# A change to a kernel

A Trainium2 kernel in raw Bass. Each change is traced through the code before it is run; then its result is given, and at the end why.

## The inputs

The reference program's inputs, by name, type and shape:

~~~text
x: float32 [8, 256, 512]
pos_BxS: int32 [8, 256]
cond_2048: float32 [8, 512]
mask_1x1xSxS_ff0: float32 [1, 1, 256, 256]
L0_cond_ln1_w: float32 [512]
L0_cond_ln1_tw: float32 [512, 512]
L0_cond_ln2_w: float32 [512]
L0_cond_ln2_tw: float32 [512, 512]
L0_cond_Wq: float32 [512, 512]
L0_cond_Wk: float32 [64, 512]
L0_cond_Wv: float32 [64, 512]
L0_cond_Wo: float32 [512, 512]
L0_cond_Wg: float32 [2048, 512]
L0_cond_Wu: float32 [2048, 512]
L0_cond_Wd: float32 [512, 2048]
L1_cond_Wqkv: float32 [1536, 512]
L1_cond_q_bias: float32 [512]
L1_cond_v_bias: float32 [512]
L1_cond_scale_mul_log: float32 [1, 16, 1, 1]
L1_cond_Wproj: float32 [512, 512]
L1_cond_bproj: float32 [512]
L1_cond_Wada: float32 [3072, 512]
L1_cond_bada: float32 [3072]
L1_cond_Wfc1: float32 [2048, 512]
L1_cond_bfc1: float32 [2048]
L1_cond_Wfc2: float32 [512, 2048]
L1_cond_bfc2: float32 [512]
L2_cond_W_ada: float32 [1024, 512]
L2_cond_b_ada: float32 [1024]
L2_cond_Wq: float32 [512, 512]
L2_cond_Wkd: float32 [128, 512]
L2_cond_Wku: float32 [128, 128]
L2_cond_Wvu: float32 [128, 128]
L2_cond_Wo: float32 [512, 512]
L3_cond_W1: float32 [8, 64, 256]
L3_cond_b1: float32 [8, 256]
L3_cond_W2: float32 [8, 256, 64]
L3_cond_b2: float32 [8, 64]
L3_cond_emb_W: float32 [512, 1024]
L3_cond_emb_b: float32 [1024]
L3_cond_ln_g: float32 [512]
L3_cond_ln_b: float32 [512]
L3_cond_out_W: float32 [512, 512]
L3_cond_out_b: float32 [512]
~~~

## The kernel

This version passes the check below. Parts that the changes do not touch are left out, as marked.

~~~python
import math
from contextlib import ExitStack
import concourse.bass as bass
import numpy as np
from concourse import mybir
F32 = mybir.dt.float32
F32R = mybir.dt.float32r
I32 = mybir.dt.int32
ACT = mybir.ActivationFunctionType
ALU = mybir.AluOpType
AX = mybir.AxisListType.X
TOK = 2048
NB = 4
ADA_TILES = 48
COLS = {}
def _cols():
    at = 0
    for name, n in (("ln1_w", 4), ("ln2_w", 4), ("bada1", 24), ("bproj", 4), ("q_bias", 4), ("bfc1", 16),
                    ("bfc2", 4), ("bada2", 8), ("emb_b", 8), ("ln_g", 4), ("ln_b", 4), ("out_b", 4),
                    ("b1", 16), ("b2", 4), ("sml", 4), ("invf", 1), ("head", 4)):
        COLS[name] = at
        at += n
    return at
NCOL = _cols()
UNIT = 2048
class Queue:
    def __init__(self, sem):
        self.sem, self.n, self.items, self.seen = sem, 0, [], {}
    def wait(self, *tokens):
        for t in tokens:
            if t is None:
                continue
            if isinstance(t, list):
                self.wait(*t)
                continue
            sem, value = t
            if self.seen.get(id(sem), 0) < value:
                self.seen[id(sem)] = value
                self.items.append((None, sem, value))
    def __call__(self, fn, *tokens):
        self.wait(*tokens)
        self.n += 1
        self.items.append((fn, self.sem, 1))
        return (self.sem, self.n)
    def quiet(self, fn, *tokens):
        self.wait(*tokens)
        self.items.append((fn, None, 0))
    def dma(self, fn, sem, count, *tokens):
        self.wait(*tokens)
        self.items.append((fn, sem, 16))
        return (sem, 16 * count)
    def run(self, eng):
        for fn, sem, value in self.items:
            if fn is None:
                eng.wait_ge(sem, value)
            else:
                ins = fn(eng)
                if sem is not None:
                    ins.then_inc(sem, value)
class Ring:
    def __init__(self, bufs):
        self.bufs, self.free, self.at = bufs, [[] for _ in bufs], 0
    def take(self):
        n = len(self.bufs)
        idle = [i for i in range(n) if self.free[(self.at + i) % n] is not None]
        assert idle, "all in use"
        k = (self.at + idle[0]) % n
        self.at = (k + 1) % n
        free, self.free[k] = self.free[k], None
        return k, self.bufs[k], free
def halves(ap):
    return ap.rearrange("p (b s) -> p b s", b=2)
def program(nc, xT, pos, condT, biasd, cols, vbrow, consts, tab2, wpack, adaw, out):
    ctx = ExitStack()
    with ctx:
        def sb(name, shape, dt=F32, st=ctx):
            return st.enter_context(nc.sbuf_tensor(name, shape, dt))
        def sem(name):
            return ctx.enter_context(nc.semaphore(name))
        P, A, D, G, S = (Queue(sem(n)) for n in ("s_pe", "s_act", "s_dve", "s_pool", "s_sp"))
        X = sb("X", [128, 4, TOK])
        W = sb("W", [128, 4, 2, UNIT], F32R)
        ST = sb("ST", [128, 2, 512])
        T = sb("T", [128, 2, 512])
        MEAN = sb("MEAN", [128, 512])
        RSTD = sb("RSTD", [128, 512])
        FB = sb("FB", [128, 3, 512])
        ident = sb("ident", [128, 128])
        ones = sb("ones", [128, 128])
        CV = sb("CV", [128, NCOL])
        ADA = sb("ADA", [128, ADA_TILES, 8])
        CT = sb("CT", [128, 2, 4, 8])
        SM = sb("SM", [128, 4])
        NM = sb("NM", [128, 4, 12])
# ... lines 95 to 97 left out
        banks = [ctx.enter_context(nc.psum_tensor(f"B{i}", [128, 512], F32)) for i in range(8)]
        SP = Ring(banks[0:4])
        TP = DP = Ring(banks[4:8])
        F = Ring([FB[:, i, :] for i in range(3)])
        NMR = Ring([NM[:, i, :] for i in range(4)])
        def col(name, i=0):
            return CV[:, COLS[name] + i:COLS[name] + i + 1]
        s_c, s_x, s_o = sem("s_c"), sem("s_x"), sem("s_o")
        nconst = [0]
        def const(dst, src):
            nconst[0] += 1
            return S.dma(lambda e: e.dma_start(dst, src), s_c, nconst[0])
        const(ident[:, :], consts[0])
        const(CV[:, :], cols)
        T_CONST = const(CT[:, 0, :, :], condT)
# ... lines 113 to 118 left out
        T_ONES = G(lambda e: e.memset(ones[:, :], 1.0))
        T_SILU = A(lambda e: e.activation(CT[:, 1, :, :], CT[:, 0, :, :], ACT.Silu), T_CONST)
# ... lines 121 to 126 left out
        def stage_load(src):
            k, buf, free = stage.take()
            st_n[k] += 1
            return k, buf, S.dma(lambda e: e.dma_start(buf, src), s_st[k], st_n[k], *free)
        def load(u, pieces=4):
            s = u % 4
            for p in range(pieces):
                k, buf, t = stage_load(wpack[:, u * UNIT + 512 * p:u * UNIT + 512 * p + 512])
                hi, lo = (W[:, s, i, 512 * p:512 * p + 512] for i in (0, 1))
                th = G(lambda e, hi=hi, buf=buf: e.tensor_scalar(hi, buf, 1.0, 0.0, ALU.mult, ALU.add), t, wfree[s])
                tl = G(lambda e, hi=hi, lo=lo, buf=buf: e.tensor_tensor(lo, buf, hi.bitcast(F32), ALU.subtract), th)
                stage.free[k] = [tl]
            wready[u] = tl
        def wv(u, off, k, n, c0, c1):
            a = off + k * n
            return tuple(W[:, u % 4, i, a + c0:a + c1] for i in (0, 1))
        ada_tok = {}
        def ada(j):
# ... lines 145 to 165 left out
        def product(bank, parts, x_w_ready, n=512, closes=True):
            P.wait(*x_w_ready)
            last = len(parts) - 1
            for i, (w, x) in enumerate(parts):
                P.quiet(lambda e, w=w, x=x, i=i: e.matmul(bank, w[0], x[0], start=(i == 0), stop=False))
                P.quiet(lambda e, w=w, x=x: e.matmul(bank, w[0], x[1], start=False, stop=False))
                fn = lambda e, w=w, x=x, i=i: e.matmul(bank, w[1], x[0], start=False, stop=(i == last))
                if i < last:
                    P.quiet(fn)
            return P(fn)
        def split(hi, lo, src, ready, ehi=None, elo=None):
            if ehi is A:
                th = A(lambda e: e.activation(hi, src, ACT.Copy), *ready)
            else:
                th = D(lambda e: e.tensor_copy(hi, src), *ready)
            q = elo or D
            tl = q(lambda e: e.tensor_tensor(lo, src, hi.bitcast(F32), ALU.subtract), th, *ready)
            return [th, tl]
        norm_free = {"T0": [], "T1": [], "MEAN": [], "RSTD": [], "R4": []}
        def total(ready):
            k, bank, free = DP.take()
            tp = P(lambda e: e.matmul(bank[:, :], ones[:, :], T[:, 0, :], start=True, stop=True), *ready, *free)
            return k, bank, tp
        def norm_stats(src, ready, centred, eps):
            nf = norm_free
# ... lines 191 to 239 left out
        def norm_final(src, hdst, n, scale_j, shift_j, free, toks, act=None):
            tr, tm = norm_free["stats"]
            for c in range(4):
# ... lines 243 to 269 left out
                yield
        def run(steps):
            for _ in steps:
                pass
        def xs(n):
            return lambda c: X[:, c, 512 * n:512 * n + 512]
        xready = [[xload[n]] for n in range(NB)]
        def attention(L, u0, hfree0, prefetch, hook):
# ... lines 278 to 280 left out
            with st:
                H = sb(f"H_{L}", [128, 2, 4, 512], F32R, st)
                Q = sb(f"Q_{L}", [128, 2, 2, 512], F32R, st)
                KB = sb(f"KB_{L}", [128, 2, 2, nh, 256], F32R, st)
                CX = sb(f"CX_{L}", [128, 2, 4, 512], F32R, st)
                KH = sb(f"KH_{L}", [128, 2, 512], F32R, st)
                V = sb(f"V_{L}", [128, 2, 4, 128], F32, st)
                SS = sb(f"SS_{L}", [128, 3, nh, 256], F32, st)
                PT = sb(f"PT_{L}", [128, 2, 2, nh, 128], F32, st)
                TB = sb(f"TB_{L}", [128, 2, 512], F32, st)
                rotm = sb(f"rotm_{L}", [128, 128], F32, st) if L != 1 else None
                F4 = sb(f"F4_{L}", [128, 512], F32, st) if L == 1 else None
            CK = W[:, (u0 + 1) % 4, :, 1024:1536]
# ... lines 294 to 297 left out
            def nstats(n):
                return norm_stats(xs(n), xready[n], L > 0, eps)
            def nfinal(n):
                for c in range(4):
                    for q in (A, D):
                        q.wait(ada_tok[scale_j + c], ada_tok[shift_j + c] if shift_j is not None else None)
                hready[n] = []
                yield from norm_final(xs(n), lambda c: (H[:, 0, c, :], H[:, 1, c, :]), n, scale_j, shift_j,
                                      list(hfree), hready[n])
            run(nstats(0))
            run(nfinal(0))
            yield
            barrier = [(q.sem, q.n) for q in (P, A, D, G)]
# ... lines 311 to 330 left out
            def trig(n):
                kf, f, ff = F.take()
                npos[0] += 1
                t = S.dma(lambda e: e.dma_start(f.bitcast(I32),
                                                pos[0:1, 512 * n:512 * n + 512].broadcast_to([128, 512])),
                          s_tb, npos[0], *ff)
                kg, g, gf = F.take()
                t = D(lambda e: e.tensor_copy(g, f.bitcast(I32)), t, *gf)
                t = D(lambda e: e.tensor_scalar(g, g, col("invf"), None, ALU.mult), t)
                big = 12582912.0
                t = D(lambda e: e.tensor_scalar(f, g, 1.0 / (2 * math.pi), big, ALU.mult, ALU.add), t)
                t = D(lambda e: e.tensor_scalar(f, f, big, None, ALU.subtract), t)
                for c in TWO_PI:
                    t = D(lambda e, c=c: e.scalar_tensor_tensor(g, f, -c, g, ALU.mult, ALU.add), t)
                t1 = D(lambda e: e.tensor_scalar(f, g, PI, -PI, ALU.min, ALU.max), t)
                ts = A(lambda e: e.activation(TB[:, 1, :], f, ACT.Sin), t1, *tab["free"])
                t = D(lambda e: e.tensor_scalar(g, g, math.pi / 2, None, ALU.add), t)
                t = D(lambda e: e.tensor_scalar(f, g, PI, -2 * math.pi, ALU.is_gt, ALU.mult), t, ts)
                t = D(lambda e: e.tensor_tensor(g, g, f, ALU.add), t)
                t = D(lambda e: e.tensor_scalar(g, g, PI, -PI, ALU.min, ALU.max), t)
                tc = A(lambda e: e.activation(TB[:, 0, :], g, ACT.Sin), t)
                F.free[kf], F.free[kg] = [t, ts], [tc]
                tab["ready"] = [ts, tc]
            qslot = Ring([Q[:, i, :, :] for i in range(2)])
            vslot = Ring([V[:, i, :, :] for i in range(2)])
            kbfree = [[tz], [tz]]
            qr, vr, kr = {}, {}, [None, None]
            khfree, khr = [], [None]
            r16free = [[], []]
            hp = [(H[:, 0, c, :], H[:, 1, c, :]) for c in range(4)]
            def rope(bank, tp, kb):
                kf, f, ff = F.take()
                tf = A(lambda e: e.activation(f, bank[:, :], ACT.Copy), tp, *ff)
                DP.free[kb] = [tf]
                yield
                k2, b2, fr2 = DP.take()
                t2 = P(lambda e: e.matmul(b2[:, :], rotm[:, :], f, start=True, stop=True), tf, *fr2)
                kg, g, gf = F.take()
                if L == 0:
                    cos, sin = halves(TB[:, 0, :]), halves(TB[:, 1, :])
                else:
                    cos, sin = (TB[:, 0, 256 * x:256 * x + 256].unsqueeze(1).broadcast_to([128, 2, 256]) for x in (0, 1))
                td = D(lambda e: e.tensor_tensor(halves(g), halves(b2[:, :]), sin, ALU.mult), t2, *tab["ready"], *gf)
                DP.free[k2] = [td]
                tc = G(lambda e: e.tensor_tensor(halves(f), halves(f), cos, ALU.mult), t2, *tab["ready"])
                t = D(lambda e: e.tensor_tensor(f, f, g, ALU.add), td, tc)
                F.free[kg] = [t]
                tab["free"] = [td, tc]
                yield kf, f, t
            def unit_norm(bank, tp, kb, bias, smc, x):
                kf, f, ff = F.take()
                kg, g, gf = F.take()
                if bias is None:
                    tf = A(lambda e: e.activation(f, bank[:, :], ACT.Copy), tp, *ff)
                    tg = A(lambda e: e.activation(g, bank[:, :], ACT.Square), *gf)
                else:
                    tf = A(lambda e: e.activation(f, bank[:, :], ACT.Identity, bias=bias), tp, *ff)
                    tg = A(lambda e: e.activation(g, bank[:, :], ACT.Square, bias=bias), *gf)
                DP.free[kb] = [tf, tg]
                yield
                k2, b2, fr2 = DP.take()
                P.wait(tg, *fr2)
                for m in range(4):
                    t2 = P(lambda e, m=m: e.matmul(b2[:, 4 * m:4 * m + 4], g[:, 128 * m:128 * m + 128],
                                                   CV[:, COLS["head"]:COLS["head"] + 4], start=True, stop=True))
                r0, r1 = R16[:, x, 0, :], R16[:, x, 1, :]
                td = D(lambda e: e.tensor_scalar(r0, b2[:, 0:16], 1e-24, None, ALU.max), t2, *r16free[x])
                DP.free[k2] = [td]
                tg = G(lambda e: e.tensor_tensor(r1, r0, mhalf[:, :], ALU.pow), td, *r16free[x])
                r16free[x] = [A(lambda e: e.activation(g.rearrange("p (a d) -> p a d", d=32),
                                                       r1.unsqueeze(2).broadcast_to([128, 16, 32]), ACT.Copy), tg, t2)]
                yield
                k3, b3, fr3 = DP.take()
                P.wait(*r16free[x], *fr3)
                for m in range(4):
                    t3 = P(lambda e, m=m: e.matmul(b3[:, 128 * m:128 * m + 128],
                                                   g[:, 128 * m:128 * m + 128], ident[:, :], start=True, stop=True))
                F.free[kg] = [t3]
                t = D(lambda e: e.scalar_tensor_tensor(f, f, smc, b3[:, :], ALU.mult, ALU.mult), t3, tf, T_SM)
                DP.free[k3] = [t]
                yield kf, f, t
            def dense(n, unit, off, ncols, c0, c1):
                kb, bank, free = DP.take()
                tp = product(bank[:, :], [(wv(unit, off, c, ncols, c0, c1), hp[c]) for c in range(4)],
                             [wready[unit], *hready[n], *free])
                return kb, bank, tp
            s_kb = [sem(f"s_kb{L}{i}") for i in range(2)]
            nkb = [0, 0]
            def fill(b):
                for x in range(nh):
                    p = slice(hd * x, hd * x + hd)
                    nkb[b] += 1
                    t = S.dma(lambda e, p=p, x=x: e.dma_start(
                    KB[p, b, :, x, :].bitcast(F32), KH[p, :, 256 * b:256 * b + 256].bitcast(F32)),
                              s_kb[b], nkb[b], *kbfree[b], *khr[0])
                kr[b] = [t]
                khfree.append(t)
            def piece_q(n, t):
                kb, bank, tp = dense(n, u0, 0, 512, 128 * t, 128 * t + 128)
                if L == 1:
                    un = unit_norm(bank, tp, kb, col("q_bias", t), SM[:, t:t + 1], 0)
                    next(un)
                    yield
                    next(un)
                    yield
                    kf, f, tq = next(un)
                else:
                    ro = rope(bank, tp, kb)
                    next(ro)
                    yield
                    kf, f, tq = next(ro)
                ks, q, qf = qslot.take()
                tk = split(q[:, 0, :], q[:, 1, :], f, [tq, *qf], None, G)
                F.free[kf] = tk
                qr[n, t] = (ks, q, tk)
            def piece_k(n, t):
                if L == 1:
                    kb, bank, tp = dense(n, u0 + 1, 0, 512, 128 * t, 128 * t + 128)
                    un = unit_norm(bank, tp, kb, None, 1.0, 1)
                    next(un)
                    yield
                    next(un)
                    yield
                    kf, f, tq = next(un)
                elif L == 0:
                    kb, bank, tp = dense(n, u0 + 1, 0, 128, 0, 128)
                    ro = rope(bank, tp, kb)
                    next(ro)
                    yield
                    kf, f, tq = next(ro)
                else:
                    kb, bank, tp = dense(n, u0 + 1, 0, 128, 0, 128)
                    tk = split(CK[:, 0, :], CK[:, 1, :], bank[:, :], [tp, *ckfree], A)
                    DP.free[kb] = tk
                    ckr[0] = tk
                    yield
                    kb, bank, free = DP.take()
                    tp = product(bank[:, :], [(wv(u0 + 1, 512, 0, 128, 0, 128), (CK[:, 0, :], CK[:, 1, :]))],
                                 [*tk, *free])
                    ro = rope(bank, tp, kb)
                    next(ro)
                    yield
                    kf, f, tq = next(ro)
                khr[0] = split(KH[:, 0, :], KH[:, 1, :], f, [tq, *khfree], None, G)
                khfree.clear()
                F.free[kf] = khr[0]
            def piece_v(n, t):
                kb, bank, free = DP.take()
                vc = 64 if L == 0 else 128
                for m in range(4):
                    dst = bank[:, m * vc:m * vc + vc]
                    tk = slice(128 * m, 128 * m + 128)
                    if L == 2:
                        parts = [((CK[:, 0, tk], CK[:, 1, tk]), wv(u0 + 1, 640, 0, 128, 0, 128))]
                        tp = product(dst, parts, [*ckr[0], *free])
                        ckfree[:] = [tp]
                    else:
                        w = [wv(u0 + 1, 512, c, 64, 0, 64) if L == 0 else
                             wv(u0 + 2, 0, c, 512, 128 * t, 128 * t + 128) for c in range(4)]
                        parts = [((H[:, 0, c, tk], H[:, 1, c, tk]), w[c]) for c in range(4)]
                        tp = product(dst, parts, [wready[u0 + 1 if L == 0 else u0 + 2], *hready[n], *free])
                ks, v, vf = vslot.take()
                vs = bank[:, 0:4 * vc].rearrange("p (m d) -> p m d", m=4)
                if L == 1:
                    vb = TB[:, 1, 128 * t:128 * t + 128].unsqueeze(1).broadcast_to([128, 4, 128])
                    tv = D(lambda e: e.tensor_tensor(v, vs, vb, ALU.add), tp, ttb, *vf)
                else:
                    tv = A(lambda e: e.activation(v[:, :, 0:vc], vs, ACT.Copy), tp, *vf)
                DP.free[kb] = [tv]
                vr[n, t] = (ks, v, tv)
            ckfree, ckr = [], [None]
            sslot = Ring([SS[:, i, :, :] for i in range(3)])
            sr = {}
            sc = {0: 0.125, 1: 1.0, 2: 1.0 / math.sqrt(32.0)}[L]
            def unit(i):
                return i // 8, (i // 2) % 4, i % 2
            def keys(qt):
                return 128 if L == 2 and qt == 0 else 256
            def scores(i, qt):
                n, t, b = unit(i)
                ks, q, tq = qr[n, t]
                w = keys(qt)
                per = 512 // w
                qs = slice(256 * b + 128 * qt, 256 * b + 128 * qt + 128)
                srcs, tps, bks = [], [], []
                for j in range(nh // per):
                    kb, bank, free = SP.take()
                    bks.append(kb)
                    kk = [KB[:, b, x, per * j:per * j + per, 0:w] for x in (0, 1)]
                    tps.append(product(bank[:, :].rearrange("p (h k) -> p h k", h=per),
                                       [((q[:, 0, qs], q[:, 1, qs]), kk)], [*kr[b], *tq, *free]))
                    srcs += [bank[:, w * x:w * x + w] for x in range(per)]
                if qt == 1:
                    kbfree[b] = [tps[-1]]
                    if b == 1:
                        qslot.free[ks] = [tps[-1]]
                k3, s, sf = sslot.take()
                kn, nm, nf = NMR.take()
                if L == 0:
                    tm = D(lambda e: e.reduce_max(nm[:, 0:2], bank[:, :].rearrange("p (h k) -> p h k", h=2), AX),
                           tps[-1], *nf)
                else:
                    bias = TB[:, 0, 256 * qt:256 * qt + w] if L == 1 else TB[:, 1, 256 * qt:256 * qt + w]
                    for h in range(nh):
                        tm = D(lambda e, h=h: e.tensor_tensor_reduce(
                            out=s[:, h, 0:w], in0=srcs[h], in1=bias, scale=1.0, scalar=-3.0e38, op0=ALU.add,
                            op1=ALU.max, accum_out=nm[:, h:h + 1]), tps[h // per], ttb, *sf, *nf)
                    for kb in bks:
                        SP.free[kb] = [tm]
                tn = D(lambda e: e.tensor_scalar(nm[:, 4:4 + nh], nm[:, 0:nh], -sc, None, ALU.mult), tm)
                for h in range(nh):
                    src = srcs[h] if L == 0 else s[:, h, 0:w]
                    te = A(lambda e, h=h, src=src: e.activation(s[:, h, 0:w], src, ACT.Exp, bias=nm[:, 4 + h:5 + h],
                                                               scale=sc, accum_out=nm[:, 8 + h:9 + h]), tn, *sf)
                if L == 0:
                    for kb in bks:
                        SP.free[kb] = [te]
                return k3, s, kn, nm, te
            def normalise(i, qt, state):
                k3, s, kn, nm, te = state
                w = keys(qt)
                tr = D(lambda e: e.reciprocal(nm[:, 0:nh], nm[:, 8:8 + nh]), te)
                for h in range(nh):
                    tg = G(lambda e, h=h: e.tensor_scalar(s[:, h, 0:w], s[:, h, 0:w], nm[:, h:h + 1], 1.0,
                                                          ALU.mult, ALU.mult), tr)
                NMR.free[kn] = [tg]
                sr[i, qt] = (k3, s, tg)
            pslot = Ring([PT[:, i, :, :, :] for i in range(2)])
            pr = {}
            def turn(i, qt):
                k3, s, ts = sr[i, qt]
                kts = keys(qt) // 128
                kp, p, pf = pslot.take()
                toks = []
                per = 4 // nh
                P.wait(ts)
                for k0 in range(0, kts, per):
                    kb, bank, free = TP.take()
                    P.wait(*free)
                    for x in range(per):
                        for h in range(nh):
                            tp = P(lambda e, h=h, x=x, k0=k0, bank=bank: e.transpose(
                                bank[:, 128 * (nh * x + h):128 * (nh * x + h) + 128],
                                s[:, h, 128 * (k0 + x):128 * (k0 + x) + 128], ident[:, :]))
                    dst = p[:, k0:k0 + per, :, :].rearrange("p a h q -> p (a h q)")
                    if (k0 + (qt if nh == 2 else 0)) % 2 == 0:
                        toks.append(A(lambda e, dst=dst, bank=bank: e.activation(dst, bank[:, :], ACT.Copy), tp, *pf))
                    else:
                        toks.append(D(lambda e, dst=dst, bank=bank: e.tensor_copy(dst, bank[:, :]), tp, *pf))
                    TP.free[kb] = [toks[-1]]
                sslot.free[k3] = [tp]
                pr[i, qt] = (kp, p, toks)
            cxfree = []
            cxr = {}
            def values(i, qt):
                n, t, b = unit(i)
                kv, v, tv = vr[n, t if L == 1 else 0]
                kb, bank, free = DP.take()
                kp, p, toks = pr[i, qt]
                kts = keys(qt) // 128
                P.wait(tv, *free, *toks)
                for kt in range(kts):
                    for h in range(nh):
                        vcol = slice(0, 64) if L == 0 else slice(32 * h, 32 * h + 32)
                        tp = P(lambda e, h=h, vcol=vcol, kt=kt: e.matmul(
                            bank[hd * h:hd * h + hd, 0:128], v[:, 2 * b + kt, vcol], p[:, kt, h, :],
                            start=(kt == 0), stop=(kt == kts - 1)))
                pslot.free[kp] = [tp]
                if b == 1 and qt == 1 and (L == 1 or t == 3):
                    vslot.free[kv] = [tp]
                o = slice(256 * b + 128 * qt, 256 * b + 128 * qt + 128)
                tk = split(CX[:, 0, t, o], CX[:, 1, t, o], bank[:, 0:128], [tp, *cxfree], A)
                DP.free[kb] = tk
                cxr.setdefault(n, []).extend(tk)
            uo = u0 + (3 if L == 1 else 2)
            def outp(n, m):
                kb, bank, free = DP.take()
                tp = product(bank[:, :], [(wv(uo, 0, c, 512, 128 * m, 128 * m + 128), (CX[:, 0, c, :], CX[:, 1, c, :]))
                                          for c in range(4)], [wready[uo], *cxr[n], *free])
                xb = X[:, m, 512 * n:512 * n + 512]
                if L == 1:
                    kf, f, ff = F.take()
                    for b in range(2):
                        h = slice(256 * b, 256 * b + 256)
                        g = ADA[:, 8 + m, 2 * n + b:2 * n + b + 1]
                        t = D(lambda e, h=h, g=g: e.tensor_scalar(
                            f[:, h], bank[:, h], col("bproj", m), g, ALU.add, ALU.mult), tp, ada_tok[8 + m], *ff)
                    DP.free[kb] = [t]
                    t = G(lambda e: e.tensor_tensor(xb, xb, f, ALU.add), t)
                    F.free[kf] = [t]
                else:
                    t = D(lambda e: e.tensor_tensor(xb, xb, bank[:, :], ALU.add), tp)
                    DP.free[kb] = [t]
                xready[n] = xready[n] + [t]
                cxfree[:] = [tp]
            todo = {}
            def at(h, fn):
                todo.setdefault(h, []).append(fn)
            def steps(gen, hs):
                for h in hs[:-1]:
                    at(h, lambda: next(gen, None))
                at(hs[-1], lambda: run(gen))
            for n in range(NB):
                for t in range(4):
                    s4 = 4 * (4 * n + t) - 6
                    if s4 < -2:
                        continue
                    if L == 1:
                        steps(piece_q(n, t), [s4 - 0.5, s4, s4 + 1])
                        steps(piece_k(n, t), [s4 + 0.5, s4 + 1, s4 + 2])
                        at(s4 + 2, lambda n=n, t=t: piece_v(n, t))
                    elif L == 0:
                        steps(piece_q(n, t), [s4 - 0.5, s4])
                        if t == 0:
                            steps(piece_k(n, t), [s4 + 0.5, s4 + 1])
                            at(s4 + 2, lambda n=n, t=t: piece_v(n, t))
                    else:
                        steps(piece_q(n, t), [s4 + 0.5, s4 + 1])
                        if t == 0:
                            steps(piece_k(n, t), [s4 - 0.5, s4, s4 + 1])
                            at(s4 + 2, lambda n=n, t=t: piece_v(n, t))
                    if L == 1 or t == 0:
                        at(s4 + (2 if L == 1 else 1), lambda: fill(0))
                        at(s4 + 3, lambda: fill(1))
                if n + 1 < NB:
                    steps(nstats(n + 1), [16 * n + x for x in (1, 3, 4, 5, 6)])
                    last = 16 * n + {0: 6, 1: 8, 2: 7}[L]
                    at(last, lambda: hfree.__setitem__(slice(None), [(P.sem, P.n)]))
                    steps(nfinal(n + 1), [last, last, last + 1, last + 1])
                    if L == 0:
                        at(last + 1, lambda n=n: trig(n + 1))
                    for m in range(4):
                        at(16 * n + 16 + (m // 2) / 2, lambda n=n, m=m: outp(n, m))
            for h, units in prefetch.items():
                for u in units:
                    def pre(u=u):
                        wfree[u % 4] = (P.sem, P.n)
                        load(u)
                    at(h, pre)
            at(58, lambda: hook([(P.sem, P.n)]) if hook else None)
            if L == 0:
                trig(0)
            run(piece_q(0, 0))
            run(piece_k(0, 0))
            piece_v(0, 0)
            fill(0)
            fill(1)
            for h in range(-2, 64):
                for fn in todo.get(h - 0.5, []):
                    fn()
                if h + 2 < 64:
                    ij = divmod(h + 2, 2)
                    state = scores(*ij)
                if h >= 1:
                    values(*divmod(h - 1, 2))
                if h >= 0:
                    turn(*divmod(h, 2))
                for fn in todo.get(h, []):
                    fn()
                if h + 2 < 64:
                    normalise(*ij, state)
            values(31, 1)
            for m in range(4):
                outp(3, m)
            wfree[uo % 4] = (P.sem, P.n)
            if L == 1:
                F.bufs.pop()
                assert F.free.pop() is not None
                F.at %= 3
            yield
        def mlp(L, u0, hfree0, hook):
            st = ExitStack()
            with st:
                H = sb(f"HM_{L}", [128, NB, 2, 4, 512], F32R, st)
                GG = sb(f"GG_{L}", [128, 2, 2, 2, 512], F32R, st)
                GB = sb(f"GB_{L}", [128, 4, 8], F32, st)
            scale_j = {0: 4, 1: 20}[L]
            shift_j = {0: None, 1: 28}[L]
            hready = {}
            def norm(n):
                yield from norm_stats(xs(n), xready[n], L > 0, 1e-6)
                for c in range(4):
                    for q in (A, D):
                        q.wait(ada_tok[scale_j + c], ada_tok[shift_j + c] if shift_j is not None else None)
                hready[n] = []
                yield from norm_final(xs(n), lambda c: (H[:, n, 0, c, :], H[:, n, 1, c, :]), n,
                                      scale_j, shift_j, hfree0 if n == 0 else [], hready[n])
            run(norm(0))
            yield -1
            barrier = [(q.sem, q.n) for q in (P, A, D, G)]
            for q in (P, A, D, G, S):
                q.wait(*barrier)
            gslot = Ring([GG[:, i, :, :, :] for i in range(2)])
            gr = {}
            def units(c):
                if L == 0:
                    g = u0 + (c // 2) * 3 + (0 if c % 2 == 0 else 2)
                    return (g, 0), (u0 + (c // 2) * 3 + 1, 1024 * (c % 2))
                return (u0 + c, 0), (u0 + c, 1024)
            def done(k):
                seen = set()
                for c, n in order[k + 1:]:
                    seen |= {units(c)[0][0], units(c)[1][0]}
                c, n = order[k]
                return sorted({units(c)[0][0], units(c)[1][0]} - seen)
            def up(k):
                c, n = order[k]
                (u, _), _ = units(c)
                kg, g, gf = gslot.take()
                toks = []
                for j in range(2):
                    bks, tps = [], []
                    for x in range(2 if L == 0 else 1):
                        kb, bank, free = SP.take()
                        bks.append((kb, bank))
                        tps.append(product(bank[:, :], [
                            (wv(u, 1024 * x, kc, 256, 128 * j, 128 * j + 128), (H[:, n, 0, kc, :], H[:, n, 1, kc, :]))
                            for kc in range(4)], [wready[u], *hready[n], *free]))
                    kf, f, ff = F.take()
                    b0 = bks[0][1]
                    if L == 0:
                        b1 = bks[1][1]
                        t = A(lambda e, f=f, b0=b0: e.activation(f, b0[:, :], ACT.Silu), tps[0], *ff)
                        SP.free[bks[0][0]] = [t]
                        t = D(lambda e, f=f, b1=b1: e.tensor_tensor(f, f, b1[:, :], ALU.mult), t, tps[1])
                        SP.free[bks[1][0]] = [t]
                    else:
                        bias = col("bfc1", 2 * c + j)
                        t = A(lambda e, f=f, b0=b0, bias=bias: e.activation(f, b0[:, :], ACT.Gelu_apprx_tanh, bias=bias),
                              tps[0], *ff)
                        SP.free[bks[0][0]] = [t]
                    sp = split(g[:, 0, j, :], g[:, 1, j, :], f, [t, *gf], A)
                    F.free[kf] = sp
                    toks += sp
                gr[k] = (kg, g, toks)
            def down(k):
                c, n = order[k]
                _, (u, off) = units(c)
                kg, g, toks = gr[k]
                for m in range(4):
                    ring = (TP, DP)[m % 2]
                    kb, bank, free = ring.take()
                    tp = product(bank[:, :], [(wv(u, off, kc, 512, 128 * m, 128 * m + 128), (g[:, 0, kc, :], g[:, 1, kc, :]))
                                              for kc in range(2)], [wready[u], *toks, *free])
                    xb = X[:, m, 512 * n:512 * n + 512]
                    if L == 0:
                        t = D(lambda e, xb=xb, bank=bank: e.tensor_tensor(xb, xb, bank[:, :], ALU.add), tp,
                              *xready[n])
                    else:
                        t0 = []
                        for b in range(2):
                            h = slice(256 * b, 256 * b + 256)
                            gm = ADA[:, 12 + m, 2 * n + b:2 * n + b + 1]
                            if c == 0:
                                gb = GB[:, m, 2 * n + b:2 * n + b + 1]
                                t0 = [D(lambda e, xb=xb, h=h, gb=gb: e.tensor_scalar(
                                    xb[:, h], xb[:, h], gb, None, ALU.add), T_GB, *hready[n], *xready[n])]
                            t = D(lambda e, xb=xb, h=h, gm=gm, bank=bank: e.scalar_tensor_tensor(
                                xb[:, h], bank[:, h], gm, xb[:, h], ALU.mult, ALU.add), tp, *t0, *xready[n])
                    ring.free[kb] = [t]
                gslot.free[kg] = [tp]
                xready[n] = [t]
            if L == 1:
                for m in range(4):
                    T_GB = D(lambda e, m=m: e.tensor_scalar(GB[:, m, :], ADA[:, 12 + m, :], col("bfc2", m), None, ALU.mult),
                             ada_tok[12 + m])
            up(0)
            for k in range(32):
                if k + 1 < 32:
                    up(k + 1)
                if k < NB - 1:
                    run(norm(k + 1))
                down(k)
                for u in done(k):
                    wfree[u % 4] = (P.sem, P.n)
                if k == 29:
                    hook([(P.sem, P.n)])
                yield k
        order = [(0, 0), (1, 0), (0, 1), (1, 1), (0, 2), (0, 3), (1, 2), (1, 3)]
        order += [(c, n) for c in range(2, 8) for n in range(NB)]
        def tail(u0, hfree0):
            st = ExitStack()
            with st:
                XH = sb("XH", [128, 2, 4, 512], F32R, st)
                HH = sb("HH", [128, 2, 2, 4, 512], F32R, st)
                Z = sb("Z", [128, 2, 4, 512], F32R, st)
                Y = sb("Y", [128, 4, 512], F32, st)
            tg = []
            for c in range(4):
                s, h = ADA[:, 40 + c, :], ADA[:, 44 + c, :]
                t = D(lambda e, s=s, h=h, c=c: e.scalar_tensor_tensor(h, s, col("ln_b", c), h, ALU.mult, ALU.add),
                      ada_tok[40 + c], ada_tok[44 + c])
                tg.append(D(lambda e, s=s, c=c: e.tensor_scalar(s, s, col("ln_g", c), None, ALU.mult), t))
            xhr, xhfree, yr, yfree, zfree, zr = {}, list(hfree0), {}, [], [], {}
            hslot = Ring([HH[:, i, :, :, :] for i in range(2)])
            def xsplit(n):
                toks = []
                for c in range(4):
                    toks.append(split(XH[:, 0, c, :], XH[:, 1, c, :], xs(n)(c), [*xready[n], *xhfree], A, G))
                xhr[n] = toks
            def groups(n):
                toks = []
                hs = {}
                def first(t):
                    kh, h, hf = hslot.take()
                    ht = []
                    for m in range(4):
                        kb, bank, free = SP.take()
                        tp = product(bank[:, :], [(wv(u0, 512 * t, 0, 512, 128 * m, 128 * m + 128),
                                                   (XH[:, 0, t, :], XH[:, 1, t, :]))], [wready[u0], *xhr[n][t], *free])
                        kf, f, ff = F.take()
                        b = col("b1", 4 * t + m)
                        ta = A(lambda e, f=f, bank=bank, b=b: e.activation(f, bank[:, :], ACT.Gelu, bias=b), tp, *ff)
                        SP.free[kb] = [ta]
                        sp = split(h[:, 0, m, :], h[:, 1, m, :], f, [ta, *hf])
                        F.free[kf] = sp
                        ht += sp
                    hs[t] = (kh, h, ht)
                    if t == 3:
                        xhfree[:] = [(P.sem, P.n)]
                def second(t):
                    kh, h, ht = hs[t]
                    kb, bank, free = DP.take()
                    tp = product(bank[:, :], [(wv(u0 + 1, 512 * t, m, 128, 0, 128), (h[:, 0, m, :], h[:, 1, m, :]))
                                              for m in range(4)], [wready[u0 + 1], *ht, *free])
                    hslot.free[kh] = [tp]
                    ty = A(lambda e: e.activation(Y[:, t, :], bank[:, :], ACT.Identity, bias=col("b2", t)), tp, *yfree)
                    DP.free[kb] = [ty]
                    toks.append(ty)
                first(0)
                for t in range(4):
                    if t < 3:
                        first(t + 1)
                    second(t)
                yr[n] = toks
            def znorm(n):
                yield from norm_stats(lambda c: Y[:, c, :], yr[n], True, 1e-5)
                A.wait(*tg)
                zr[n] = []
                yield from norm_final(lambda c: Y[:, c, :], lambda c: (Z[:, 0, c, :], Z[:, 1, c, :]), n, 40, 44,
                                      list(zfree), zr[n], ACT.Silu)
                yfree[:] = zr[n]
            def last(n):
                for m in range(4):
                    kb, bank, free = TP.take()
                    tp = product(bank[:, :], [(wv(u0 + 2, 0, c, 512, 128 * m, 128 * m + 128), (Z[:, 0, c, :], Z[:, 1, c, :]))
                                              for c in range(4)], [wready[u0 + 2], *zr[n], *free])
                    xb = X[:, m, 512 * n:512 * n + 512]
                    t = D(lambda e, xb=xb, bank=bank, m=m: e.scalar_tensor_tensor(
                        xb, bank[:, :], col("out_b", m), xb, ALU.add, ALU.add), tp, *xready[n])
                    TP.free[kb] = [t]
                    nout[0] += 1
                    S.dma(lambda e, xb=xb, m=m: e.dma_start(out[:, m, 512 * n:512 * n + 512], xb), s_o, nout[0], t)
                zfree[:] = [tp]
# ... lines 885 to 891 left out
            for n in range(NB):
# ... lines 893 to 895 left out
                if n + 1 < NB:
                    groups(n + 1)
                last(n)
            S.wait((s_o, 16 * nout[0]))
            yield
        T_SM0 = D(lambda e: e.tensor_scalar(SM[:, :], CV[:, COLS["sml"]:COLS["sml"] + 4], math.log(100.0), None, ALU.min))
        T_SM = A(lambda e: e.activation(SM[:, :], SM[:, :], ACT.Exp), T_SM0)
# ... lines 903 to 911 left out
        def early(name, make):
            def hook(free):
                phases[name] = make(free)
                next(phases[name])
            return hook
        first = attention(0, 0, [], {54: [4], 56: [5]}, early("mlp0", lambda free: mlp(0, 3, free, hook_a1)))
        hook_a1 = early("att1", lambda free: attention(1, 15, free, {54: [19], 55: [20], 56: [21]}, hook_m1))
# ... lines 919 to 947 left out
        def _(eng):
            S.run(eng)
        @block.gpsimd
        def _(eng):
            G.run(eng)
        @block.scalar
        def _(eng):
            A.run(eng)
        @block.vector
        def _(eng):
            D.run(eng)
        @block.tensor
        def _(eng):
            P.run(eng)
def _last_use(L, u, k):
    if L == 0:
        g, w = divmod(u - 3, 3)
        c = 2 * g + (0 if w == 0 else 1)
    else:
        c = u - 19
    return k >= {0: 5, 1: 7}.get(c, 4 * c + 3)
PI = 3.1415925
_c1 = 6.28125
_c2 = float(np.float32(np.round((2 * math.pi - _c1) * 2 ** 19) / 2 ** 19))
_c3 = float(np.float32(2 * math.pi - _c1 - _c2))
TWO_PI = (_c1, _c2, _c3)
def _rows(w):
    k = w.shape[0] // 128
    return np.ascontiguousarray(w.reshape(k, 128, w.shape[1]).transpose(1, 0, 2).reshape(128, -1))
def _vec(v):
    return np.ascontiguousarray(v.reshape(-1, 128).T)
def kernel(**inputs):
    import concourse.bacc as bacc
# ... lines 981 to 984 left out
    def unit(*parts):
        u = np.concatenate(parts, axis=1)
        if u.shape[1] < UNIT:
            u = np.concatenate([u, np.zeros((128, UNIT - u.shape[1]), f)], axis=1)
        units.append(u)
# ... lines 990 to 1016 left out
    for e in range(8):
        t, r = divmod(e, 2)
        gw1[t, 64 * r:64 * r + 64, 256 * r:256 * r + 256] = g["L3_cond_W1"][e]
        for m in range(2):
# ... lines 1021 to 1030 left out
    cols = np.concatenate([
# ... lines 1032 to 1035 left out
        np.tile(inv, 4)[:, None], np.repeat(np.eye(4, dtype=f), 32, axis=0)], axis=1)
# ... lines 1037 to 1048 left out
    ang = np.tile(fr.astype(f), 8)[:, None].astype(f) * np.arange(256, dtype=f)[None]
# ... lines 1050 to 1062 left out
    aps = [nc.dram_tensor(f"in_{k}", a.shape, mybir.dt.from_np(a.dtype), kind="ExternalInput").ap()
           for k, a in arrays.items()]
    o = nc.dram_tensor("out_xT", (128, 4, TOK), F32, kind="ExternalOutput").ap()
    program(nc, *aps, o)
    r = run_bass_kernel_spmd(nc, [{f"in_{k}": a for k, a in arrays.items()}], core_ids=[0])
    y = r.results[0]["out_xT"]
    return np.ascontiguousarray(y.transpose(2, 1, 0)).reshape(8, 256, 512)
~~~

## The check

Each version is built for the chip and then run in the instruction-level simulator with its race detector on. The run must end, and the outputs must be finite and agree with the reference within bounds. A version can fail by a data race, a semaphore race, a deadlock, NaN or inf, wrong values, a read of memory that it has not written, or a refusal by the build. The simulator fills memory that was never written with NaN and refuses most reads of bytes that still belong to an earlier tile.

## Change 1, to the kernel above

~~~diff
--- before.py
+++ after.py
@@ -524,6 +524,11 @@
                     kbfree[b] = [tps[-1]]
                     if b == 1:
                         qslot.free[ks] = [tps[-1]]
+                return srcs, tps, bks, bank
+            def softmax(i, qt, state):
+                srcs, tps, bks, bank = state
+                w = keys(qt)
+                per = 512 // w
                 k3, s, sf = sslot.take()
                 kn, nm, nf = NMR.take()
                 if L == 0:
@@ -638,7 +643,7 @@
                     if L == 1:
                         steps(piece_q(n, t), [s4 - 0.5, s4, s4 + 1])
                         steps(piece_k(n, t), [s4 + 0.5, s4 + 1, s4 + 2])
-                        at(s4 + 2, lambda n=n, t=t: piece_v(n, t))
+                        at(s4 + 1.5, lambda n=n, t=t: piece_v(n, t))
                     elif L == 0:
                         steps(piece_q(n, t), [s4 - 0.5, s4])
                         if t == 0:
@@ -655,12 +660,14 @@
                 if n + 1 < NB:
                     steps(nstats(n + 1), [16 * n + x for x in (1, 3, 4, 5, 6)])
                     last = 16 * n + {0: 6, 1: 8, 2: 7}[L]
+                    if L == 1:
+                        last -= 0.5
                     at(last, lambda: hfree.__setitem__(slice(None), [(P.sem, P.n)]))
-                    steps(nfinal(n + 1), [last, last, last + 1, last + 1])
+                    steps(nfinal(n + 1), [last, last + 0.5, last + 0.5, last + 1])
                     if L == 0:
                         at(last + 1, lambda n=n: trig(n + 1))
                     for m in range(4):
-                        at(16 * n + 16 + (m // 2) / 2, lambda n=n, m=m: outp(n, m))
+                        at(16 * n + 16, lambda n=n, m=m: outp(n, m))
             for h, units in prefetch.items():
                 for u in units:
                     def pre(u=u):
@@ -676,15 +683,17 @@
             fill(0)
             fill(1)
             for h in range(-2, 64):
+                if h >= 1:
+                    values(*divmod(h - 1, 2))
                 for fn in todo.get(h - 0.5, []):
                     fn()
                 if h + 2 < 64:
                     ij = divmod(h + 2, 2)
                     state = scores(*ij)
-                if h >= 1:
-                    values(*divmod(h - 1, 2))
                 if h >= 0:
                     turn(*divmod(h, 2))
+                if h + 2 < 64:
+                    state = softmax(*ij, state)
                 for fn in todo.get(h, []):
                     fn()
                 if h + 2 < 64:
~~~

### Trace

1. The hunks in order.
 - Hunk 1 ends `scores` with `return srcs, tps, bks, bank` and puts the rest under `softmax(i, qt, state)`. It touches rings `sslot`, `NMR` and `SP`, and buffers SS and NM.
 - Hunk 2 moves L=1 `piece_v` from `s4 + 2` to `s4 + 1.5`. It touches V slots, H reads and DP banks.
 - Hunk 3 sets `last -= 0.5` for L=1, respaces the `nfinal` steps to `[last, last + 0.5, last + 0.5, last + 1]`, and puts all four `outp` calls at `16 * n + 16`. It touches H, X, CX and F.
 - Hunk 4 moves `values` to the top of the iteration and runs `softmax` after `turn`. It touches PT, V, CX, DP banks and SS.

2. Names in `softmax`. The moved body uses `srcs`, `tps`, `bks`, `bank`, `w`, `per`, `nh`, `sc`, `ttb`, `qt`, `L`. The first four come from `state`, `w` and `per` are recomputed, `qt` is a parameter, and the rest are outer names. It does not use `n`, `t`, `b`, `ks` or `q`. For L=0, `reduce_max` reads `bank`: with nh=2 and per=2 only one bank is taken, and it is the one returned. `state = softmax(*ij, state)` then yields the 5-tuple `k3, s, kn, nm, te` that `normalise` unpacks, under the same `h + 2 < 64` guard.

3. SP banks between `scores` and `softmax`. Could another take find the ring empty, or reuse a bank too early? Between the two stands only `turn`, which uses `TP`, banks 4 to 7. `scores` takes at most two of banks 0 to 3 (nh=4, w=256, per=2). `softmax` sets `SP.free[kb]` to `[tm]` or `[te]` in the same iteration. Each bank's next matmul waits on those tokens through `*free`, so no two engines meet in a bank, which the Trainium skill's PSUM page says would raise an error rather than stall.

4. SS slots. Formerly at h the slots of h, h+1 and h+2 were all held before `turn(h)` released one. Now `turn(h)` runs `sslot.free[k3] = [tp]` first, so the take for h+2 finds at least one idle slot. The round-robin gives slot (h+2) mod 3, whose last user was h-1; its `turn(h-1)` token is carried in `sf`. For L≠0 the D write waits on `*sf`; for L=0 the A write does. NM is taken in `softmax` and returned in `normalise` of the same iteration, with four slots. Nothing is exhausted.

5. `values` at the top. At h it needs `pr` of index h-1, made by `turn(h-1)` in the previous iteration. At h=1 that is `pr[0, 0]` from h=0; at h=63 it takes index 62, and the line after the loop takes `values(31, 1)`. PT has two slots: `values(h-1)` returns its slot before `turn(h)` takes one, as before. `vr` for the first V is made by `piece_v(0, 0)` before the loop.

6. V slots for L=1. Let u = 4n+t, so s4 = 4u-6 and `piece_v` has key 4u-4.5, which runs as `todo.get(h - 0.5)` at h = 4u-4. Is a V slot idle? The two slots hold u-2 and u-1. The last `values` of u-2 has index 4(u-2)+3 = 4u-5 and runs at h = 4u-4. In the new loop `values` precedes the half-step list, so `vslot.free[kv] = [tp]` is set first. For u=2 that is h=4, index 3: correct. For u=15 it is h=56, index 55: also correct. For u=1 the key is -0.5, which h=0 visits, with slot 1 unused. The D write waits on `*vf`. Had `values` stayed below the half-step list, the assert would have fired; it does not.

7. H overwritten by the earlier `nfinal`, L=1. The keys are now 16n+7.5, 8, 8, 8.5. The last H readers of block n have t=3, s4=16n+6: q's `dense` at 5.5, k's at 6.5, `piece_v` at 7.5. At key 7.5, `piece_v` is appended in the `t` loop, before the `hfree` lambda and before the first `nfinal` step. The list therefore runs `piece_v`, then sets `hfree` to the count including its products, then `list(hfree)` is evaluated inside the generator. The tensor engine page says matmuls complete in program order, so that one count covers the uncounted `quiet` matmuls too.

8. `nfinal` for the others. L=0 has keys 16n+6, 6.5, 6.5, 7; its last `dense` on H is at 5.5. L=2 has 7, 7.5, 7.5, 8; its last is at 6.5. The next block reads H first at 9.5, after the last step of any variant. `nstats` ends at 16n+6 before L=1's 7.5; for L=0 key 6 appends `nstats` before `nfinal`. The body of `norm_final` is left out; the printed schedule keeps its step count and order. Float keys such as 16n+8.0 equal the integer keys.

9. F ring. For L=1 there are four buffers, implied by the final `F.bufs.pop()` and `F.at %= 3`. q of a unit holds two from s4-0.5 to s4+1, and k holds two from s4+0.5 to s4+2. All four are held only between s4+0.5 and s4+1. At 16n+16 the unit with s4 = 16n+14 has finished q at 15 and still has k holding two. The `outp` calls come first in that list, and each takes and returns one buffer, so two idle buffers suffice. At 7.5 to 8.5 only k holds buffers, until 8, so even an unseen take in `norm_final` would have two. For L=0, `trig` still runs after the last `nfinal` step at key `last + 1`, with no rope open.

10. CX with all `outp` at 16n+16. Index 16n+15 goes through `values` at the top of h = 16n+16, so `cxr[n]` is complete before `outp`. The next CX writer, index 16n+16, runs at the top of h = 16n+17. Would it overwrite CX before m=2 and 3 have read? Under the old 16.5 keys with `values` first, it would. Now all four precede it, and `cxfree[:] = [tp]` holds the last product, on which `split` waits.

11. Weights and the next phase. L=1 prefetch reuses slot 3 at 54, slot 0 at 55 and slot 1 at 56. The last q, k and v products are recorded at 53.5, 54.5 and 55.5, each before the `wfree` snapshot. The hook at 58 passes a count past the last H read at 55.5. KB refills at s4+2 and s4+3 keep their order to `scores`, since both stayed in place.

12. Could the reorder deadlock? Every wait uses a token returned by an instruction recorded earlier, so recording order satisfies all queues at once. No semaphore is added, and each DMA's count still grows in its own order.

13. Forecast. Nothing found fails. The riskiest new access is `piece_v` at 16n+7.5 sharing its key with the H refill, and needing a V slot in the same iteration. It is closed by the append order before `hfree.__setitem__` and by `values` placed above `todo.get(h - 0.5)`. The change should pass; the residual doubt is the unprinted `norm_final` and the hidden phase calls.

Verdict before the run: it passes the check (chance of passing: 92 in 100).

### Result

The version passed the check.

## Why change 1 passed

A near version failed with a data race:

~~~text
RaceCondition: Single-core race (core 0)
WRITE(CX_0) without proper synchronization with prior op READ(CX_0) which is PE instruction #480, but this WRITE is only synchronized with PE instructions through #465.
Prior Instruction I-12423 :  PE Matmult out=[dt.float32@B7_set:[[512, 128], [1, 512]]] in=[dt.float32r@CX_0_set:[[4096, 128], [1, 512]], dt.float32r@W_set+10624:[[16384, 128], [1, 128]]] start_tensor_calc=False stop_tensor_calc=False tile_size=(128, 128) tile_position=(0, 0) 
[cut]
~~~

From that version to this one:

~~~diff
--- before.py
+++ after.py
@@ -668,5 +668,5 @@
                         at(last + 1, lambda n=n: trig(n + 1))
                     for m in range(4):
-                        at(16 * n + 16 + (m // 2) / 2, lambda n=n, m=m: outp(n, m))
+                        at(16 * n + 16, lambda n=n, m=m: outp(n, m))
             for h, units in prefetch.items():
                 for u in units:
~~~

The place most easily broken is the reuse of CX between blocks, because `values` now runs at the top of each iteration. The next block's first `values`, index 16n+16, runs at the top of h = 16n+17. It copies into `CX[:, 0, 0, 0:128]` and the low half, waiting only on its own matmul and on `cxfree`.

With the old keys, `outp` for m = 2 and 3 sits at 16n+16.5, and `todo.get(h - 0.5)` runs it at h = 16n+17, after that `values`. At that moment `cxfree` names only m = 1. In the kernel before the change the half-step list stood above `values`, so all four readers were recorded first.

The near version's message shows this: the prior read is of CX_0 from its start. Weight offset 10624 = 2·4096 + 2048 + 384 is slot 2, low half, column 384, which is m = 3, c = 0. The write was synchronised only through #465, before read #480. The printed part of the message does not name the writer; in the printed code only the `split` in `values` writes CX.

The line `at(16 * n + 16, lambda n=n, m=m: outp(n, m))` puts all four readers before that write, and `cxfree[:] = [tp]` then holds m = 3. The rule comes from the code and the message: a write must be ordered after every earlier reader of the bytes it overwrites. That waiting on the last matmul covers earlier ones rests on the Trainium skill's TensorE page, which says matmuls complete in program order.

The trace in hindsight. Step 10 decided the case: it placed index 16n+16 at the top of h = 16n+17 and saw that 16.5 keys with `values` first would break CX, which the near version's race confirms in the simulator. Step 13 named the `piece_v` and H refill pair as the riskiest instead; those checks also hold. Steps 8 and 9 leaned on the left-out body of `norm_final`, and step 9 inferred the fourth F buffer from `F.bufs.pop()`; the pass settles both doubts for the check, not for the chip. Step 6's remark that the assert would fire with `values` lower is not run.

To carry over. When the writer of a shared buffer moves earlier in a software-pipelined loop, list every reader queued at half-step keys and check that each is recorded, and covered by the free token, before the next write.
